# A change to a kernel

A Trainium2 kernel in raw Bass. Each change is traced through the code before it is run; then its result is given, and at the end why.

## The inputs

From the reference program:

~~~python
kernel_name = 'mk_perceiver_d1_seqx_r4_f44c73'
~~~

The reference program's inputs, by name, type and shape:

~~~text
x: float32 [16, 64, 512]
ctx_512: float32 [16, 1601, 128]
L0_xattn_Wq: float32 [512, 512]
L0_xattn_Wkv_expand: float32 [1024, 128]
L0_xattn_Wout: float32 [512, 512]
L0_attn_q_a_w: float32 [192, 512]
L0_attn_q_a_ln_w: float32 [192]
L0_attn_q_b_w: float32 [5120, 192]
L0_attn_kv_a_w: float32 [192, 512]
L0_attn_kv_a_ln_w: float32 [128]
L0_attn_kv_b_w: float32 [5120, 128]
L0_attn_o_w: float32 [512, 1280]
L0_ffn_gate_w: float32 [64, 512]
L0_ffn_gate_up_proj: float32 [64, 512, 384]
L0_ffn_down_proj: float32 [64, 192, 512]
L0_ffn_shared_gate_w: float32 [384, 512]
L0_ffn_shared_up_w: float32 [384, 512]
L0_ffn_shared_down_w: float32 [512, 384]
~~~

## The kernel

This version passes the check below. Parts that the changes do not touch are left out, as marked.

~~~python
from contextlib import ExitStack
import numpy as np
import concourse.bass as bass
from concourse import mybir
B, SQ, D = 16, 64, 512
TOK = B * SQ
P = 128
NT = TOK // P
KD = D // P
XH, XD, XL = 16, 32, 128
MH, DN, DR, DV = 20, 192, 64, 64
QR, KL = 192, 128
E, TOPK, CAP, FI = 64, 6, 128, 192
SI = 2 * FI
H3 = FI // 3
R = 4
ROWS = TOK + CAP
NEG = -1.0e30
FLOOR = -3.0e38
C_ID, C_MASK, C_BEFORE, C_IOTA, C_ONES = 0, 128, 256, 384, 512
C_COS, C_SIN, C_TOK = 640, 704, 768
C_SPARE, C_EPS5, C_EPS6, C_HEAD, C_COLS = 776, 777, 778, 779, 784
def constant_table():
# ... lines 24 to 36 left out
    c[:, C_COS:C_COS + DR] = np.tile(cos, (2, 1))
    c[:, C_SIN:C_SIN + DR] = np.tile(sin, (2, 1))
# ... lines 39 to 44 left out
def attend(units, between):
    o = []
    for u in range(len(units) + 3):
        if u < len(units):
            o.append(("S",) + units[u])
        o.extend(between.get(u, []))
        for lag, kind in ((1, "R"), (2, "T"), (3, "A")):
            if 0 <= u - lag < len(units):
                o.append((kind,) + units[u - lag])
    return o
def job(t, *names):
    return [("job", n, t) for n in names]
def keys(t, *groups):
    return [("K", ("A", g), t) for g in groups]
def second_and_next(t, cross=True, start=True):
    b = [(("B", k), t) for k in range(MH // 4)]
    a = [(("A", k), t + 1) for k in range(XH // 4)]
# ... lines 62 to 93 left out
        o += job(t + 1, "x2T")
    o += job(t, "o2") + [("stat", "ln3", t)]
    o += job(t + 2, "k") + keys(t + 2, 0, 1) if start else job(t, "u01" if cross else "d3")
    if cross:
        o += job(t + 1, "a")
    o.append(("norm", "ln3", t))
    if start:
        o += job(t + 2, "q")
    elif cross:
        o += job(t, "u02")
    return o + job(t, "x3T")
def last_steps(t):
    o = job(t, "gl1", "g10", "gt1") + [("exps", 1, t)] + job(t, "g11", "g12") + [("top", 1, t)] + job(t, "u10", "u11")
    o += [("rank", None, t)] + job(t, "u12", "d4") + [("slots", k, t) for k in range(NT)] + [("turn", None, t)]
    return o + job(t, "d5", "d6", "d7")
def first_steps():
    o = [("stat", "ln1", 0), ("norm", "ln1", 0), ("ctx", "ctx", 0)] + job(0, "v", "k") + keys(0, 0, 1) + job(0, "xT", "q")
    o += [("stat", "ln1", 1), ("norm", "ln1", 1)]
    o += attend([(("A", k), 0) for k in range(XH // 4)],
                {1: keys(0, 2), 2: [("ctx", "ctx", 1)] + keys(0, 3) + job(0, "M0"), 3: job(0, "M1"), 4: job(0, "M2"), 5: job(0, "M3")})
    o += job(0, "M4", "M5", "M6", "M7")
    o += job(1, "xT", "v") + job(0, "o") + [("stat", "ln2", 0), ("norm", "ln2", 0)] + job(0, "x2T", "M8")
    return o + job(1, "k") + keys(1, 0, 1) + job(0, "a") + job(1, "q") + job(0, "M9")
O2_BEGIN = 6
REPEATS = 3
FIRST = first_steps()
LOOP = second_and_next(0) + second_and_next(1)
LAST = second_and_next(6, start=False) + second_and_next(7, cross=False, start=False) + last_steps(7)
ALL = FIRST + [(k, n, t + 2 * i) for i in range(REPEATS) for k, n, t in LOOP] + LAST
NTH = {kind: {(n, t): c for c, (n, t) in enumerate((n, t) for k, n, t in ALL if k == kind)} for kind in ("job", "S")}
PER_LOOP = {kind: sum(k == kind for k, _, _ in LOOP) for kind in ("job", "S")}
NJOBS, NUNITS = len(NTH["job"]), len(NTH["S"])
assert PER_LOOP["job"] % 2 == 0 and PER_LOOP["S"] % 6 == 0
def nth(kind, name, i, t):
    if type(i) is int:
        return NTH[kind][name, t + 2 * i]
    n = [NTH[kind][name, t + 2 * k] - k * PER_LOOP[kind] for k in range(REPEATS)]
    assert min(n) == max(n), (name, t, n)
    return n[0]
def build(nc, x, ctxT, consts, wqT, wkvT, woutT, waT, lnq, lnkv, wqb, wqrT, wkb, wvbT, woT,
          gateT, gate_up, down, sgT, suT, sdT, out):
    fp32, u32 = mybir.dt.float32, mybir.dt.uint32
    ALU, ACT, AX = mybir.AluOpType, mybir.ActivationFunctionType, mybir.AxisListType
    hold = ExitStack()
    with hold:
        x3n_rows = nc.dram_tensor("x3n_rows", [ROWS, D], fp32).ap()
        sums = [nc.dram_tensor(f"sums{k}", [ROWS, D], fp32).ap() for k in range(2)]
        def sb(name, shape, dt=fp32):
            return hold.enter_context(nc.sbuf_tensor(name, shape, dt))
        cst = sb("cst", [P, C_COLS])
# ... lines 144 to 146 left out
        ARENA = 43700
        arena = sb("arena", [P, ARENA])
        used = [0]
        def take(*shape):
            n = int(np.prod(shape))
            v = arena[:, used[0]:used[0] + n]
            used[0] += n
            assert used[0] <= ARENA, used
            if len(shape) == 2:
                v = v.rearrange("p (a b) -> p a b", b=shape[1])
            elif len(shape) == 3:
                v = v.rearrange("p (a b c) -> p a b c", b=shape[1], c=shape[2])
            return v
# ... lines 160 to 174 left out
        mark = used[0]
        wqb0, wqb1, wkb0, wkb1 = take(MH, QR), take(MH, QR), take(MH, KL), take(MH, KL)
        end_attention = used[0]
        used[0] = mark
        WoT, v2, qr, c2T, ql = take(MH // 2, D), take(MH * DV), take(MH // 2, P), take(MH // 2, P), take(MH, P)
        qc0, qc1, klT = take(P), take(P), take(P)
        assert used[0] <= end_attention
        used[0] = 0
        WgT, WsgT, WsuT = take(KD, E), take(KD, SI), take(KD, SI)
        assert used[0] <= dead_at_last_two
        used[0] = dead_at_last_two
        WsdT = take(SI // P, D)
        assert used[0] <= dead_at_last_two + KD * D
        lgT, lg, ex = take(TOK), take(NT, E), take(NT, E)
        top_w, top_i, top_f = take(NT, 8), take(NT, 8).bitcast(u32), take(NT, 8)
        choice, chosen_by = take(NT * TOPK, E), take(NT, E)
        hid_second = take(SI // P, 512)
        assert used[0] <= dead_at_last_tile
        used[0] = dead_at_last_tile
        wgu, wd0, wd1 = take(R, KD, 2 * FI), take(R, D), take(R, D)
        gx, gxT, eo = take(R, D), take(2, D), take(R, D)
        silu_e, hid_e = take(2, 3 * P), take(2, 2 * P)
        idx_w = take(2, E)
        spare = take(E)
        gather_rows, add_rows = take(R).bitcast(u32), take(R).bitcast(u32)
        row_of = take(E).bitcast(u32)
        before, rank_of = take(NT, E), take(NT * TOPK)
        mark = used[0]
        hot = take(NT * TOPK, P)
        used[0] = mark
        scratch = take(NT * TOPK, E)
        used[0] = mark + NT * TOPK * P
        odd_sums = arena[:, used[0]:used[0] + NT * D].rearrange("p (a b) -> p a b", b=D)
        pair = take(NT * TOPK, 2, E)
        LN = ("ln1", "ln2", "ln3")
        stat = small[:, 0:6]
        mv = {n: small[:, 6 + 2 * k:8 + 2 * k] for k, n in enumerate(LN)}
        std = {n: small[:, 12 + k:13 + k] for k, n in enumerate(LN)}
        rstd = {n: small[:, 15 + k:16 + k] for k, n in enumerate(LN)}
        ss, rms, rrms = (small[:, 18 + 2 * k:20 + 2 * k] for k in range(3))
        lnq0, lnq1, lnk = small[:, 26:27], small[:, 27:28], small[:, 28:29]
        mx, nmx, den, rden = (sb(n, [P, 3, 4]) for n in ("mx", "nmx", "den", "rden"))
        mx8, sum8, rsum8 = small[:, 32:40], small[:, 40:48], small[:, 48:56]
        ident, mask = cst[:, C_ID:C_ID + P], cst[:, C_MASK:C_MASK + P]
        eps5, eps6 = cst[:, C_EPS5:C_EPS5 + 1], cst[:, C_EPS6:C_EPS6 + 1]
        def bank_pair(name):
            return [hold.enter_context(nc.psum_tensor(f"{name}{k}", [P, 512], fp32)) for k in range(2)]
        job_bank, s_bank, t_bank, a_bank = (bank_pair(n) for n in ("job_bank", "s_bank", "t_bank", "a_bank"))
        PER = {}
        def sem(name, per=0):
            s = hold.enter_context(nc.semaphore(name))
            PER[name] = per
            return s, name
        def at(s, i, k):
            return i * PER[s[1]] + k
        def tiles(i, t):
            return i * 2 + (t + 1)
        def units(name, i, t, behind=0):
            n = nth("S", name, i, t) + 1 - behind
            return n if type(i) is int else i * PER_LOOP["S"] + n
        def wait_unit(eng, s, name, i, t, behind=0):
            if nth("S", name, i, t) + 1 > behind:
                eng.wait_ge(s[0], units(name, i, t, behind))
# ... lines 238 to 241 left out
        copied = [sem(f"copied{k}") for k in range(2)]
# ... lines 243 to 251 left out
        dve_chain = sem("dve_chain")
        rows_stored = sem("rows_stored")
        rows_gone = sem("rows_gone")
        zeros_stored = sem("zeros_stored")
        def bank_of(i, name, t):
            return job_bank[nth("job", name, i, t) % 2]
        def jobs(i, n):
            return n // 2 + 1 if type(i) is int else i * (PER_LOOP["job"] // 2) + (n // 2 + 1)
        def wait_filled(eng, i, name, t):
            n = nth("job", name, i, t)
            eng.wait_ge(filled[n % 2][0], jobs(i, n))
        def wait_copied(eng, i, *names, free_for=None):
            latest = {}
            if free_for is not None:
                n = nth("job", free_for[0], i, free_for[1]) - 2
                latest[n % 2] = n
            for name, t in names:
                n = nth("job", name, i, t)
                latest[n % 2] = max(n, latest.get(n % 2, n))
            for slot, n in sorted(latest.items()):
                if n >= 0:
                    eng.wait_ge(copied[slot][0], jobs(i, n))
        JOBS_IN = [(NJOBS + 1) // 2, NJOBS // 2]
        def residual(i, t):
            return x_all[:, t] if type(i) is int else x_all[:, bass.ds(i * 2 + t, 1), :].rearrange("p o d -> p (o d)")
        def tokens(i, t):
            return slice(t * P, (t + 1) * P) if type(i) is int else bass.ds(i * (2 * P) + t * P, P)
        def all_steps(eng, do):
            for kind, name, t in FIRST:
                do(0, kind, name, t)
            with eng.Fori(0, REPEATS) as i:
                for kind, name, t in LOOP:
                    do(i, kind, name, t)
            for kind, name, t in LAST:
                do(0, kind, name, t)
        lg_exp, choice_ready = sem("lg_exp"), sem("choice_ready")
        before_ready, pos_filled = sem("before_ready"), sem("pos_filled")
        pair_ready, hot_ready = sem("pair_ready"), sem("hot_ready")
        table_filled, table_copied, table_turned = sem("table_filled"), sem("table_copied"), sem("table_turned")
        rows_known = sem("rows_known")
        pool_chain = sem("pool_chain")
        sums_stored = sem("sums_stored")
        w_loaded = [sem(f"w_loaded{r}", 64) for r in range(R)]
        gx_loaded = [sem(f"gx_loaded{r}", 16) for r in range(R)]
        gx_turned, gxT_copied = sem("gx_turned", R), sem("gxT_copied", R)
        gu_filled, silu_done, hid_ready = sem("gu_filled", R), sem("silu_done", R), sem("hid_ready", R)
        rows_copied = sem("rows_copied")
        eo_filled, eo_ready = sem("eo_filled", R), sem("eo_ready", R)
        added = [sem(f"added{k}", 8 * R) for k in range(2)]
# ... lines 301 to 306 left out
        def _(sp):
            sp.sem_inc(rows_gone[0], 1)
            xt = x.rearrange("(t p) d -> p t d", p=P)
            sp.dma_start(cst[:], consts).then_inc(loaded["consts"][0], 16)
            sp.dma_start(x_all[:, 0], xt[:, 0]).then_inc(loaded["x0"][0], 16)
            sp.dma_start(ctxT_all[:, 0:2 * P], ctxT[:, 0:2 * P]).then_inc(loaded["ctx0"][0], 16)
# ... lines 313 to 332 left out
            def load_expert(i, r):
                e = i * R + r
                sp.dma_start(wgu[:, r], gate_up[bass.ds(e, 1)].rearrange("o (k p) n -> p (o k) n", p=P)).then_inc(w_loaded[r][0], 16)
                rows = down[bass.ds(e, 1)].rearrange("o (f m) n -> m (o f) n", m=3)
                for m in range(3):
                    dst = wd1[0:H3, r] if m == 2 else wd0[m * H3:(m + 1) * H3, r]
                    sp.dma_start(dst, rows[m]).then_inc(w_loaded[r][0], 16)
# ... lines 340 to 382 left out
        def _(pool):
            def stand():
                nc.gpsimd.tensor_tensor(small[:, 61:62], eps5, eps5, ALU.add)
# ... lines 386 to 389 left out
            def step(i, kind, name, t):
# ... lines 391 to 397 left out
                elif kind == "K":
# ... lines 399 to 405 left out
                    nc.gpsimd.tensor_tensor(
                        kz[:, hg % 2], kT[:, hg].unsqueeze(1).to_broadcast([P, 4, P]),
                        cst[:, C_HEAD:C_HEAD + 4].unsqueeze(2).to_broadcast([P, 4, P]), ALU.mult).then_inc(kz_ready[0], 1)
                elif kind == "R":
                    n = nth("S", name, i, t)
                    wait_unit(pool, rden_ready, name, i, t)
                    nc.gpsimd.tensor_tensor(
                        probs[:, n % 3], probs[:, n % 3], rden[:, n % 3, :].unsqueeze(2).to_broadcast([P, 4, P]),
                        ALU.mult).then_inc(norm_done[0], 1)
                elif type(i) is int and (kind, name, t) in (("job", "x3T", NT - 1), ("top", 1, NT - 1)):
                    half = int(kind == "top")
                    if half == 0:
                        wait_copied(pool, 0, ("o2", t), ("x3T", t))
                    pool.wait_ge(choice_ready[0], half + 1)
                    for k in range(half * NT // 2, (half + 1) * NT // 2):
                        of = slice(k * TOPK, (k + 1) * TOPK)
                        nc.gpsimd.tensor_scalar(pair[:, of, 0], choice[:, of], cst[:, C_TOK + k:C_TOK + k + 1], None, ALU.mult)
                        nc.gpsimd.tensor_tensor(pair[:, of, 1], choice[:, of], top_w[:, k, 0:TOPK].unsqueeze(2).to_broadcast([P, TOPK, E]),
                                                ALU.mult).then_inc(pair_ready[0], 1)
            all_steps(pool, step)
            def rows_in_place(dst, e, n):
                nc.gpsimd.tensor_copy(dst, row_of[:, bass.ds(e, 1)]).then_inc(rows_copied[0], 1)
                pool.wait_ge(rows_copied[0], n + 1)
                stand()
            def gather(i, r, n):
                pool.wait_ge(gx_turned[0], i * R + (r + 1 - R))
                rows_in_place(gather_rows[:, r:r + 1], i * R + r, n)
                nc.gpsimd.indirect_dma_start(
                    gx[:, r], None, x3n_rows, bass.IndirectOffsetOnAxis(gather_rows[:, r:r + 1], 0)
                ).then_inc(gx_loaded[r][0], 16)
            def add(i, r, n):
                pool.wait_ge(eo_ready[0], at(eo_ready, i, r + 1))
                rows_in_place(add_rows[:, r:r + 1], i * R + r, n)
                nc.gpsimd.indirect_dma_start(
                    sums[r % 2], bass.IndirectOffsetOnAxis(add_rows[:, r:r + 1], 0), eo[:, r], None,
                    compute_op=ALU.add).then_inc(added[r % 2][0], 16)
            pool.wait_ge(rows_known[0], 1)
            pool.wait_ge(zeros_stored[0], 16 * (2 + ROWS // P))
# ... lines 444 to 448 left out
            pool.wait_ge(sums_stored[0], 32)
            def adds(i, last=False):
                for r in range(R):
                    if not last:
                        gather(i + 1, r, i * 2 * R + 2 * r)
                    if type(i) is not int or i * R + r >= 2:
                        pool.wait_ge(added[r % 2][0], at(added[r % 2], i, 16 * (r // 2)))
                    add(i, r, i * 2 * R + (r if last else 2 * r + 1))
# ... lines 457 to 461 left out
        def _(act):
            act.wait_ge(loaded["consts"][0], 16)
            def step(i, kind, name, t):
                def to(dst, src=None):
                    wait_filled(act, i, name, t)
                    n = nth("job", name, i, t)
                    return nc.scalar.copy(dst, job_bank[n % 2][:, :] if src is None else src).then_inc(copied[n % 2][0], 1)
                def flat(v):
                    return v.rearrange("p a b -> p (a b)")
                if kind == "stat":
                    act.wait_ge(ln_var[name][0], tiles(i, t))
                    nc.scalar.activation(std[name], mv[name][:, 1:2], ACT.Sqrt, bias=eps5).then_inc(ln_std[name][0], 1)
                elif kind == "S":
                    n, scale = nth("S", name, i, t), (float(DN + DR) if name[0] == "B" else float(XD)) ** -0.5
                    wait_unit(act, masked_ready, name, i, t)
                    wait_unit(act, pT_ready, name, i, t, behind=3)
                    for j in range(4):
                        last = nc.scalar.activation(
# ... lines 480 to 482 left out
                elif kind == "A":
                    n, hg = nth("S", name, i, t), name[1]
                    wait_unit(act, av_ready, name, i, t)
                    if name[0] == "B":
                        last = nc.scalar.copy(c2T[:, 2 * hg:2 * hg + 2], a_bank[n % 2][:, 0:2 * P].rearrange("p (a b) -> p a b", b=P))
# ... lines 488 to 490 left out
                elif kind == "job":
                    if name[0] == "M":
                        n, m = nth("job", name, i, t), int(name[1])
                        bank = job_bank[n % 2][:, :].rearrange("p (a b c) -> p a b c", a=2, c=P)
                        wait_filled(act, i, name, t)
                        nc.scalar.copy(M0[:, 2 * m:2 * m + 2], bank[:, 0])
                        nc.scalar.copy(M1[0:QR - P, 2 * m:2 * m + 2], bank[0:QR - P, 1]).then_inc(copied[n % 2][0], 1)
                    elif name == "k":
                        to(flat(kT))
                    elif name == "x2T":
                        to(flat(x2T))
                    elif name == "a":
                        bank = bank_of(i, name, t)
                        wait_filled(act, i, name, t)
                        nc.scalar.activation(junk[:, 0:QR], bank[:, 0:QR], ACT.Square, accum_out=ss[:, 0:1])
                        nc.scalar.activation(junk[:, QR:QR + KL], bank[:, QR:QR + KL], ACT.Square, accum_out=ss[:, 1:2]).then_inc(rms_sum[0], 1)
                        act.wait_ge(rms_sum[0], tiles(i, t))
                        nc.scalar.activation(rms[:, 0:1], ss[:, 0:1], ACT.Sqrt, bias=eps6, scale=1.0 / QR)
                        nc.scalar.activation(rms[:, 1:2], ss[:, 1:2], ACT.Sqrt, bias=eps6, scale=1.0 / KL).then_inc(rms_std[0], 1)
                    elif name[0:2] == "gl":
                        h = int(name[2])
                        to(lgT[0:E, h * 512:(h + 1) * 512], bank_of(i, name, t)[0:E, :])
                    elif name[0] == "g" and name[1] != "t":
                        wait_filled(act, i, name, t)
                        n = nth("job", name, i, t)
                        hid = (hid_first, hid_second)[int(name[1])]
                        nc.scalar.activation(hid[:, int(name[2])], job_bank[n % 2][:, :], ACT.Silu).then_inc(copied[n % 2][0], 1)
                    elif name in ("v2_0", "v2_1"):
                        m = int(name[3])
                        to(v2[:, m * 512:(m + 1) * 512])
                    elif name[0] == "r":
                        m = int(name[1])
                        w = min(4, MH // 2 - 4 * m)
                        to(flat(qr[:, 4 * m:4 * m + w]), bank_of(i, name, t)[:, 0:w * P])
                    elif name[0] == "l" and int(name[1]) % 2 == 0:
                        m = int(name[1])
                        to(flat(ql[:, 4 * m:4 * m + 4]))
                    elif name == "x3T":
                        to(x3nT[:, :, tokens(i, t)], bank_of(i, name, t)[:, :].rearrange("p (k t) -> p k t", t=P))
                elif kind == "exps":
                    of = slice(name * NT // 2, (name + 1) * NT // 2)
                    wait_copied(act, i, (f"gt{name}", t))
                    nc.scalar.activation(ex[:, of], lg[:, of], ACT.Exp).then_inc(lg_exp[0], 1)
                elif kind == "turn":
                    act.wait_ge(table_filled[0], 1)
                    nc.scalar.copy(silu_e[:, 0, 0:P], a_bank[1][:, 0:P]).then_inc(table_copied[0], 1)
            all_steps(act, step)
            def turned(i, r):
                i, r = i + r // R, r % R
                act.wait_ge(gx_turned[0], at(gx_turned, i, r + 1))
                if type(i) is not int or i * R + r >= 2:
                    act.wait_ge(gu_filled[0], i * R + (r - 1))
                nc.scalar.copy(gxT[:, r % 2], t_bank[r % 2][:, :]).then_inc(gxT_copied[0], 1)
            def experts(i):
                for r in range(R):
                    if type(i) is not int or i * R + r + 1 < E:
                        turned(i, r + 1)
                    act.wait_ge(gu_filled[0], at(gu_filled, i, r + 1))
                    if type(i) is not int or i * R + r >= 2:
                        act.wait_ge(hid_ready[0], i * R + (r - 1))
                    nc.scalar.activation(silu_e[0:H3, r % 2], s_bank[r % 2][0:H3, 0:3 * P], ACT.Silu).then_inc(silu_done[0], 1)
            act.wait_ge(table_turned[0], 1)
            turned(0, 0)
            experts(0)
# ... lines 555 to 558 left out
        def _(dve):
            for n in ("consts", "x0"):
                dve.wait_ge(loaded[n][0], 16)
            def links_of(kind, name):
                return 2 if (kind, name) == ("job", "a") else int(kind in ("stat", "norm", "S"))
            links = [0]
            LINKS_PER_LOOP = sum(links_of(k, n) for k, n, _ in LOOP)
            FIRST_LINKS = sum(links_of(k, n) for k, n, _ in FIRST)
            scale_of = {"A": float(XD) ** -0.5, "B": float(DN + DR) ** -0.5}
            def step(i, kind, name, t):
                in_loop = type(i) is not int
                def chained(ins):
                    links[0] += 1
                    ins.then_inc(dve_chain[0], 1)
                    dve.wait_ge(dve_chain[0], i * LINKS_PER_LOOP + links[0] if in_loop else links[0])
                def stand():
                    if in_loop:
                        k = 59 if kind == "S" else 60
                        nc.vector.memset(small[:, k:k + 1], 0.0)
                def to(dst, src=None):
                    wait_filled(dve, i, name, t)
                    n = nth("job", name, i, t)
                    nc.vector.tensor_copy(dst, job_bank[n % 2][:, :] if src is None else src).then_inc(copied[n % 2][0], 1)
                def flat(v):
                    return v.rearrange("p a b -> p (a b)")
# ... lines 584 to 590 left out
                elif kind == "norm":
# ... lines 592 to 596 left out
                    nc.vector.tensor_scalar(dst, residual(i, t), mv[name][:, 0:1], rstd[name],
                                            ALU.subtract, ALU.mult).then_inc(ln_done[name][0], 1)
                elif kind == "S":
                    n = nth("S", name, i, t)
# ... lines 601 to 606 left out
                    chained(last)
                    nc.vector.tensor_scalar(nmx[:, n % 3], mx[:, n % 3], -scale_of[name[0]], None, ALU.mult).then_inc(masked_ready[0], 1)
                elif kind == "R":
                    n = nth("S", name, i, t)
# ... lines 611 to 617 left out
                elif kind == "job":
# ... lines 619 to 623 left out
                    elif name == "xT":
                        to(flat(xnT))
                    elif name == "q":
                        to(flat(qT))
                    elif name[0] == "l" and int(name[1]) % 2 == 1:
                        m = int(name[1])
                        to(flat(ql[:, 4 * m:4 * m + 4]))
                    elif name[0] == "u":
                        hid, m = (hid_first, hid_second)[int(name[1])], int(name[2])
                        wait_copied(dve, i, (f"g{name[1:]}", t))
                        wait_filled(dve, i, name, t)
                        nc.vector.tensor_tensor(hid[:, m], hid[:, m], bank[:, :], ALU.mult).then_inc(copied[slot][0], 1)
                    elif name[0:2] == "gt":
                        h = int(name[2])
                        of = slice(h * NT // 2, (h + 1) * NT // 2)
                        logits = bank[:, 0:NT // 2 * E].rearrange("p (t e) -> p t e", e=E)
                        wait_filled(dve, i, name, t)
                        chained(nc.vector.tensor_reduce(mx8[:, of], logits, AX.X, ALU.max))
                        nc.vector.tensor_tensor(lg[:, of], logits, mx8[:, of].unsqueeze(2).to_broadcast([P, NT // 2, E]),
                                                ALU.subtract).then_inc(copied[slot][0], 1)
                    elif name[0] == "d":
                        m = int(name[1])
                        wait_filled(dve, i, name, t)
                        nc.vector.tensor_tensor(x_all[:, m], x_all[:, m], bank[:, :], ALU.add).then_inc(copied[slot][0], 1)
                    elif name in ("o", "o2"):
                        wait_filled(dve, i, name, t)
                        nc.vector.tensor_tensor(residual(i, t), residual(i, t), bank[:, :], ALU.add).then_inc(copied[slot][0], 1)
                    elif name == "a":
                        kr = bank[:, QR + KL:QR + KL + DR]
# ... lines 653 to 661 left out
                        nc.vector.tensor_scalar(an[:, 0:QR], bank[:, 0:QR], rrms[:, 0:1], None, ALU.mult)
                        nc.vector.tensor_scalar(an[:, QR:QR + KL], bank[:, QR:QR + KL], rrms[:, 1:2], None, ALU.mult).then_inc(copied[slot][0], 1)
                    elif name == "aT":
                        wait_filled(dve, i, name, t)
# ... lines 666 to 668 left out
                        nc.vector.tensor_copy(krz[0:DR, 0], bank[0:DR, 3 * P:4 * P])
                        nc.vector.tensor_copy(krz[DR:2 * DR, 1], bank[DR:2 * DR, 3 * P:4 * P]).then_inc(copied[slot][0], 1)
                elif kind == "top":
                    half = range(name * NT // 2, (name + 1) * NT // 2)
# ... lines 673 to 680 left out
                    for k in half:
                        last = nc.vector.max_index(top_i[:, k], top_w[:, k], lg[:, k])
                    chained(last)
                    chained(nc.vector.tensor_copy(top_f[:, of], top_i[:, of]))
                    for k in half:
                        last = nc.vector.tensor_tensor(
                            choice[:, k * TOPK:(k + 1) * TOPK], cst[:, C_IOTA:C_IOTA + E].unsqueeze(1).to_broadcast([P, TOPK, E]),
                            top_f[:, k, 0:TOPK].unsqueeze(2).to_broadcast([P, TOPK, E]), ALU.is_equal)
                    last.then_inc(choice_ready[0], 1)
                    dve.wait_ge(choice_ready[0], name + 1)
                    chained(nc.vector.tensor_reduce(chosen_by[:, of], choice[:, half.start * TOPK:half.stop * TOPK].rearrange(
                        "p (t k) e -> p t e k", k=TOPK), AX.X, ALU.add))
                    if name == 1:
                        chained(nc.vector.memset(before[:, 0], 0.0))
                        for k in range(1, NT):
                            last = nc.vector.tensor_tensor(before[:, k], before[:, k - 1], chosen_by[:, k - 1], ALU.add)
                            if k < NT - 1:
                                chained(last)
                        last.then_inc(before_ready[0], 1)
                elif kind == "rank":
                    dve.wait_ge(pos_filled[0], 1)
                    for k in range(NT):
                        last = nc.vector.tensor_tensor(
                            scratch[:, k * TOPK:(k + 1) * TOPK], choice[:, k * TOPK:(k + 1) * TOPK],
                            a_bank[0][:, k * E:(k + 1) * E].unsqueeze(1).to_broadcast([P, TOPK, E]), ALU.mult)
                    chained(last)
                    chained(nc.vector.tensor_reduce(rank_of, scratch, AX.X, ALU.add))
                elif kind == "slots":
                    for n in range(name * TOPK, (name + 1) * TOPK):
                        last = nc.vector.tensor_scalar(hot[:, n], cst[:, C_IOTA:C_IOTA + P], rank_of[:, n:n + 1], None, ALU.is_equal)
                    last.then_inc(hot_ready[0], 1)
                elif kind == "turn":
                    dve.wait_ge(table_turned[0], 1)
                    chained(nc.vector.tensor_copy(idx_w.rearrange("p a b -> p (a b)"), a_bank[1][:, P:2 * P]))
                    chained(nc.vector.tensor_scalar(spare, idx_w[:, 0], 0.0, cst[:, C_SPARE:C_SPARE + 1], ALU.is_equal, ALU.mult))
                    nc.vector.scalar_tensor_tensor(row_of, idx_w[:, 0], -1.0, spare, ALU.add, ALU.add).then_inc(rows_known[0], 1)
            for kind, name, t in FIRST:
                if (kind, name, t) == ("stat", "ln1", 1):
                    dve.wait_ge(loaded["x1"][0], 16)
                step(0, kind, name, t)
# ... lines 721 to 730 left out
            def expert(i, r):
                dve.wait_ge(silu_done[0], at(silu_done, i, r + 1))
                dve.wait_ge(eo_filled[0], i * R + max(r - 1, 0) if type(i) is int and i == 0 else i * R + (r - 1))
                g = silu_e[0:H3, r % 2].rearrange("p (m t) -> p m t", t=P)
                u = s_bank[r % 2][H3:2 * H3, 0:3 * P].rearrange("p (m t) -> p m t", t=P)
                nc.vector.tensor_tensor(hid_e[0:H3, r % 2].rearrange("p (m t) -> p m t", t=P), g[:, 0:3:2], u[:, 0:3:2], ALU.mult)
                nc.vector.tensor_tensor(hid_e[H3:2 * H3, r % 2, 0:P], g[:, 1], u[:, 1], ALU.mult).then_inc(hid_ready[0], 1)
            def output(i, r):
                dve.wait_ge(eo_filled[0], at(eo_filled, i, r + 1))
                if not (type(i) is int and i == 0):
                    dve.wait_ge(added[r % 2][0], at(added[r % 2], i, 16 * (r // 2 + 1 - R // 2)))
                e = i * R + r
                w = idx_w[:, 1, bass.ds(e, 1)] if type(i) is not int else idx_w[:, 1, e:e + 1]
                nc.vector.tensor_scalar(eo[:, r], job_bank[r % 2][:, :], w, None, ALU.mult).then_inc(eo_ready[0], 1)
            for r in range(R):
                expert(0, r)
# ... lines 747 to 753 left out
            for t in range(NT):
                dve.wait_ge(even_loaded[t // (NT // 2)][0], 16)
                dve.wait_ge(odd_loaded[t][0], 16)
                nc.vector.tensor_tensor(x_all[:, t], x_all[:, t], odd_sums[:, t], ALU.add).then_inc(out_ready[0], 1)
        @block.tensor
        def _(pe):
            mm = nc.tensor.matmul
            met = set()
            def loads(*names):
                for n in names:
                    if n not in met:
                        met.add(n)
                        pe.wait_ge(loaded[n][0], 16 * (4 if n[:3] == "qkb" else 1))
            def job(i, name, t):
                n = nth("job", name, i, t)
                bank, slot = job_bank[n % 2], n % 2
                def ready(*names):
                    wait_copied(pe, i, *((m, t) for m in names), free_for=(name, t))
                if name[0] == "M":
# ... lines 773 to 810 left out
                    ready("x2T")
                    for k in range(KD):
                        last = mm(bank[:, 0:QR + KL + DR], x2T[:, k], WaT[:, k], start=k == 0, stop=k == KD - 1)
                elif name == "aT":
                    ready("a")
                    for c, (f, w) in enumerate(((0, P), (P, QR - P), (QR, KL), (QR + KL, 2 * DR))):
                        last = nc.tensor.transpose(bank[0:w, c * P:(c + 1) * P], an[:, f:f + w], ident)
                elif name[0:2] == "v2":
                    f = 512 * int(name[3])
                    w = min(512, MH * DV - f)
                    ready("aT")
                    last = mm(bank[:, 0:w], klT, WvbT[:, f:f + w], start=True, stop=True)
                elif name[0] == "r":
                    ready("aT")
                    for m in range(4 * int(name[1]), min(4 * int(name[1]) + 4, MH // 2)):
                        o = bank[:, m % 4 * P:(m % 4 + 1) * P]
                        mm(o, WqrT0[:, m * P:(m + 1) * P], qc0, start=True, stop=False)
                        last = mm(o, WqrT1[0:QR - P, m * P:(m + 1) * P], qc1[0:QR - P], start=False, stop=True)
                elif name[0] == "l":
                    ready("aT")
                    for j in range(4):
                        h, o = 4 * int(name[1]) + j, bank[:, j * P:(j + 1) * P]
                        mm(o, M0[:, h], qc0, start=True, stop=False)
                        last = mm(o, M1[0:QR - P, h], qc1[0:QR - P], start=False, stop=True)
                elif name == "o2":
                    wait_unit(pe, av_copied, ("B", MH // 4 - 1), i, t)
                    for k in range(O2_BEGIN, MH // 2):
                        last = mm(bank[:, :], c2T[:, k], WoT[:, k], start=False, stop=k == MH // 2 - 1)
                elif name[0:2] == "gl":
                    loads("gate")
                    h = int(name[2])
                    ready(*(("x3T",) if h == 1 else ()))
                    for k in range(KD):
                        last = mm(bank[0:E, :], WgT[:, k], x3nT[:, k, h * 512:(h + 1) * 512], start=k == 0, stop=k == KD - 1)
                elif name[0:2] == "gt":
                    h = int(name[2])
                    ready(f"gl{h}")
                    for k in range(NT // 2):
                        last = nc.tensor.transpose(bank[:, k * E:(k + 1) * E], lgT[0:E, h * 512 + k * P:h * 512 + (k + 1) * P], cst[0:E, C_ID:C_ID + E])
                elif name[0] in "gu":
                    loads("sg", "su")
                    ready()
                    h, m, w = int(name[1]), int(name[2]), WsgT if name[0] == "g" else WsuT
                    for k in range(KD):
                        last = mm(bank[:, :], w[:, k, m * P:(m + 1) * P], x3nT[:, k, h * 512:(h + 1) * 512], start=k == 0, stop=k == KD - 1)
                elif name[0] == "d":
                    loads("sd")
                    h, m = divmod(int(name[1]), NT // 2)
                    if m == 0:
                        wait_copied(pe, i, *((f"u{h}{k}", NT - 2 + h) for k in range(SI // P)))
                    ready()
                    for k in range(SI // P):
                        last = mm(bank[:, :], (hid_first, hid_second)[h][:, k, m * P:(m + 1) * P], WsdT[:, k], start=k == 0, stop=k == SI // P - 1)
                last.then_inc(filled[slot][0], 1)
            def step(i, kind, name, t):
                if kind == "job":
# ... lines 867 to 895 left out
                elif kind == "A":
# ... lines 897 to 900 left out
                        wait_copied(pe, i, ("v", t))
                    elif which == "B" and hg % 2 == 0:
                        wait_copied(pe, i, (f"v2_{hg // 2}", t))
                    for j in range(4):
                        h = 4 * hg + j
                        if which == "B":
                            o = a_bank[n % 2][DV * (j % 2):DV * (j % 2) + DV, j // 2 * P:j // 2 * P + P]
                            last = mm(o, v2[:, h * DV:(h + 1) * DV], probsT[:, n % 2, j], start=True, stop=True)
                        else:
                            last = mm(a_bank[n % 2][XD * j:XD * (j + 1), 0:P], v[:, t % 2, h * XD:(h + 1) * XD],
                                      probsT[:, n % 2, j], start=True, stop=True)
                    last.then_inc(av_ready[0], 1)
                elif kind == "rank":
                    pe.wait_ge(before_ready[0], 1)
                    pe.wait_ge(av_copied[0], NUNITS)
                    mm(a_bank[0][:, :], cst[:, C_BEFORE:C_BEFORE + P], chosen_by.rearrange("p t e -> p (t e)"), start=True, stop=False)
                    mm(a_bank[0][:, :], cst[:, C_ONES:C_ONES + P], before.rearrange("p t e -> p (t e)"), start=False, stop=True).then_inc(pos_filled[0], 1)
                elif kind == "slots":
                    pe.wait_ge(pair_ready[0], name + 1)
                    pe.wait_ge(hot_ready[0], name + 1)
                    for n in range(name * TOPK, (name + 1) * TOPK):
                        last = mm(a_bank[1][:, 0:P], pair[:, n].rearrange("p a e -> p (a e)"), hot[:, n], start=n == 0, stop=n == NT * TOPK - 1)
                    if name == NT - 1:
                        last.then_inc(table_filled[0], 1)
                elif kind == "turn":
                    pe.wait_ge(table_copied[0], 1)
                    nc.tensor.transpose(a_bank[1][:, P:2 * P], silu_e[:, 0, 0:P], ident).then_inc(table_turned[0], 1)
            pe.wait_ge(loaded["consts"][0], 16)
            for kind, name, t in FIRST:
                step(0, kind, name, t)
# ... lines 931 to 935 left out
            for kind, name, t in LAST:
                step(0, kind, name, t)
            def turn(i, r):
                i, r = i + r // R, r % R
                pe.wait_ge(gx_loaded[r][0], at(gx_loaded[r], i, 16))
                if type(i) is not int or i * R + r >= 2:
                    pe.wait_ge(gxT_copied[0], i * R + (r - 1))
                for k in range(KD):
                    last = nc.tensor.transpose(t_bank[r % 2][:, k * P:(k + 1) * P], gx[:, r, k * P:(k + 1) * P], ident)
                last.then_inc(gx_turned[0], 1)
            def gate_and_up(i, r):
                pe.wait_ge(w_loaded[r][0], at(w_loaded[r], i, 64))
                pe.wait_ge(gxT_copied[0], at(gxT_copied, i, r + 1))
                if type(i) is not int or i * R + r >= 2:
                    pe.wait_ge(hid_ready[0], i * R + (r - 1))
                w = wgu[:, r].rearrange("p k (f m) -> p k m f", m=3)
                for m in range(3):
                    for k in range(KD):
                        last = mm(s_bank[r % 2][:, m * P:(m + 1) * P], w[:, k, m],
                                  gxT[:, r % 2, k * P:(k + 1) * P], start=k == 0, stop=k == KD - 1)
                last.then_inc(gu_filled[0], 1)
            def down_product(i, r):
                if r < 0:
                    i, r = i - 1, r + R
                pe.wait_ge(hid_ready[0], at(hid_ready, i, r + 1))
                if type(i) is not int or i * R + r >= 2:
                    pe.wait_ge(eo_ready[0], i * R + (r - 1))
                mm(job_bank[r % 2][:, :], hid_e[:, r % 2, 0:P], wd0[:, r], start=True, stop=False)
                mm(job_bank[r % 2][:, :], hid_e[0:H3, r % 2, P:2 * P], wd1[0:H3, r], start=False, stop=True).then_inc(eo_filled[0], 1)
            def experts(i):
                for r in range(R):
                    if type(i) is not int or i * R + r + 1 < E:
                        turn(i, r + 1)
                    gate_and_up(i, r)
                    if type(i) is not int or i * R + r > 0:
                        down_product(i, r - 1)
            for k in range(2):
                pe.wait_ge(copied[k][0], JOBS_IN[k])
            pe.wait_ge(rows_known[0], 1)
            turn(0, 0)
# ... lines 976 to 980 left out
def kernel(x, ctx_512, L0_xattn_Wq, L0_xattn_Wkv_expand, L0_xattn_Wout, L0_attn_q_a_w, L0_attn_q_a_ln_w,
# ... lines 982 to 1003 left out
    aps = [nc.dram_tensor(k, v.shape, mybir.dt.from_np(v.dtype), kind="ExternalInput").ap() for k, v in arrays.items()]
    out = nc.dram_tensor("out", (TOK, D), mybir.dt.float32, kind="ExternalOutput").ap()
# ... lines 1006 to 1009 left out
~~~

## The check

Each version is built for the chip and then run in the instruction-level simulator with its race detector on. The run must end, and the outputs must be finite and agree with the reference within bounds. A version can fail by a data race, a semaphore race, a deadlock, NaN or inf, wrong values, a read of memory that it has not written, or a refusal by the build. The simulator fills memory that was never written with NaN and refuses most reads of bytes that still belong to an earlier tile.

## Change 1, to the kernel above

~~~diff
--- before.py
+++ after.py
@@ -103,8 +103,13 @@
         o += job(t, "u02")
     return o + job(t, "x3T")
 def last_steps(t):
-    o = job(t, "gl1", "g10", "gt1") + [("exps", 1, t)] + job(t, "g11", "g12") + [("top", 1, t)] + job(t, "u10", "u11")
-    o += [("rank", None, t)] + job(t, "u12", "d4") + [("slots", k, t) for k in range(NT)] + [("turn", None, t)]
+    def slots(*of):
+        return [("slots", k, t) for k in of]
+    def hot(*of):
+        return [("hot", k, t) for k in of]
+    o = job(t, "rk0", "gl1") + hot(0, 1, 2, 3) + job(t, "g10", "gt1") + [("exps", 1, t)] + job(t, "g11", "g12") + slots(0, 1)
+    o += [("top", 1, t)] + job(t, "u10") + slots(2, 3) + job(t, "rk1", "u11") + hot(4, 5) + job(t, "u12", "d4")
+    o += slots(4) + hot(6) + slots(5) + hot(7) + slots(6, 7) + [("turn", None, t)]
     return o + job(t, "d5", "d6", "d7")
 def first_steps():
     o = [("stat", "ln1", 0), ("norm", "ln1", 0), ("ctx", "ctx", 0)] + job(0, "v", "k") + keys(0, 0, 1) + job(0, "xT", "q")
@@ -185,11 +190,15 @@
         used[0] = dead_at_last_two
         WsdT = take(SI // P, D)
         assert used[0] <= dead_at_last_two + KD * D
-        lgT, lg, ex = take(TOK), take(NT, E), take(NT, E)
+        lgT, lg, ex = take(TOK // 2), take(NT, E), take(NT, E)
         top_w, top_i, top_f = take(NT, 8), take(NT, 8).bitcast(u32), take(NT, 8)
         choice, chosen_by = take(NT * TOPK, E), take(NT, E)
+        before, rank_of = take(NT, E), take(NT * TOPK)
+        mark = used[0]
         hid_second = take(SI // P, 512)
         assert used[0] <= dead_at_last_tile
+        used[0] = mark
+        picked_first = take(NT // 2 * TOPK, E)
         used[0] = dead_at_last_tile
         wgu, wd0, wd1 = take(R, KD, 2 * FI), take(R, D), take(R, D)
         gx, gxT, eo = take(R, D), take(2, D), take(R, D)
@@ -198,11 +207,10 @@
         spare = take(E)
         gather_rows, add_rows = take(R).bitcast(u32), take(R).bitcast(u32)
         row_of = take(E).bitcast(u32)
-        before, rank_of = take(NT, E), take(NT * TOPK)
         mark = used[0]
         hot = take(NT * TOPK, P)
-        used[0] = mark
-        scratch = take(NT * TOPK, E)
+        used[0] = mark + NT // 2 * TOPK * P
+        picked_second = take(NT // 2 * TOPK, E)
         used[0] = mark + NT * TOPK * P
         odd_sums = arena[:, used[0]:used[0] + NT * D].rearrange("p (a b) -> p a b", b=D)
         pair = take(NT * TOPK, 2, E)
@@ -285,7 +293,7 @@
             for kind, name, t in LAST:
                 do(0, kind, name, t)
         lg_exp, choice_ready = sem("lg_exp"), sem("choice_ready")
-        before_ready, pos_filled = sem("before_ready"), sem("pos_filled")
+        before_ready = sem("before_ready")
         pair_ready, hot_ready = sem("pair_ready"), sem("hot_ready")
         table_filled, table_copied, table_turned = sem("table_filled"), sem("table_copied"), sem("table_turned")
         rows_known = sem("rows_known")
@@ -509,16 +517,18 @@
                         nc.scalar.activation(rms[:, 1:2], ss[:, 1:2], ACT.Sqrt, bias=eps6, scale=1.0 / KL).then_inc(rms_std[0], 1)
                     elif name[0:2] == "gl":
                         h = int(name[2])
-                        to(lgT[0:E, h * 512:(h + 1) * 512], bank_of(i, name, t)[0:E, :])
+                        to(lgT[0:E], bank_of(i, name, t)[0:E, :])
                     elif name[0] == "g" and name[1] != "t":
                         wait_filled(act, i, name, t)
                         n = nth("job", name, i, t)
                         hid = (hid_first, hid_second)[int(name[1])]
+                        if name == "g10":
+                            act.wait_ge(hot_ready[0], 1)
                         nc.scalar.activation(hid[:, int(name[2])], job_bank[n % 2][:, :], ACT.Silu).then_inc(copied[n % 2][0], 1)
                     elif name in ("v2_0", "v2_1"):
                         m = int(name[3])
                         to(v2[:, m * 512:(m + 1) * 512])
-                    elif name[0] == "r":
+                    elif name[0] == "r" and name[1] != "k":
                         m = int(name[1])
                         w = min(4, MH // 2 - 4 * m)
                         to(flat(qr[:, 4 * m:4 * m + w]), bank_of(i, name, t)[:, 0:w * P])
@@ -633,6 +643,19 @@
                         wait_copied(dve, i, (f"g{name[1:]}", t))
                         wait_filled(dve, i, name, t)
                         nc.vector.tensor_tensor(hid[:, m], hid[:, m], bank[:, :], ALU.mult).then_inc(copied[slot][0], 1)
+                    elif name[0:2] == "rk":
+                        h = int(name[2])
+                        picked = (picked_first, picked_second)[h]
+                        wait_filled(dve, i, name, t)
+                        for k in range(NT // 2):
+                            n = h * NT // 2 + k
+                            last = nc.vector.tensor_tensor(
+                                picked[:, k * TOPK:(k + 1) * TOPK], choice[:, n * TOPK:(n + 1) * TOPK],
+                                bank[:, k * E:(k + 1) * E].unsqueeze(1).to_broadcast([P, TOPK, E]), ALU.mult)
+                        last.then_inc(copied[slot][0], 1)
+                        wait_copied(dve, i, (name, t))
+                        n = NT // 2 * TOPK
+                        chained(nc.vector.tensor_reduce(rank_of[:, h * n:(h + 1) * n], picked, AX.X, ALU.add))
                     elif name[0:2] == "gt":
                         h = int(name[2])
                         of = slice(h * NT // 2, (h + 1) * NT // 2)
@@ -690,22 +713,13 @@
                     dve.wait_ge(choice_ready[0], name + 1)
                     chained(nc.vector.tensor_reduce(chosen_by[:, of], choice[:, half.start * TOPK:half.stop * TOPK].rearrange(
                         "p (t k) e -> p t e k", k=TOPK), AX.X, ALU.add))
-                    if name == 1:
-                        chained(nc.vector.memset(before[:, 0], 0.0))
-                        for k in range(1, NT):
-                            last = nc.vector.tensor_tensor(before[:, k], before[:, k - 1], chosen_by[:, k - 1], ALU.add)
-                            if k < NT - 1:
-                                chained(last)
-                        last.then_inc(before_ready[0], 1)
-                elif kind == "rank":
-                    dve.wait_ge(pos_filled[0], 1)
-                    for k in range(NT):
-                        last = nc.vector.tensor_tensor(
-                            scratch[:, k * TOPK:(k + 1) * TOPK], choice[:, k * TOPK:(k + 1) * TOPK],
-                            a_bank[0][:, k * E:(k + 1) * E].unsqueeze(1).to_broadcast([P, TOPK, E]), ALU.mult)
-                    chained(last)
-                    chained(nc.vector.tensor_reduce(rank_of, scratch, AX.X, ALU.add))
-                elif kind == "slots":
+                    for k in half:
+                        last = nc.vector.memset(before[:, 0], 0.0) if k == 0 else nc.vector.tensor_tensor(
+                            before[:, k], before[:, k - 1], chosen_by[:, k - 1], ALU.add)
+                        if k < half.stop - 1:
+                            chained(last)
+                    last.then_inc(before_ready[0], 1)
+                elif kind == "hot":
                     for n in range(name * TOPK, (name + 1) * TOPK):
                         last = nc.vector.tensor_scalar(hot[:, n], cst[:, C_IOTA:C_IOTA + P], rank_of[:, n:n + 1], None, ALU.is_equal)
                     last.then_inc(hot_ready[0], 1)
@@ -820,7 +834,7 @@
                     w = min(512, MH * DV - f)
                     ready("aT")
                     last = mm(bank[:, 0:w], klT, WvbT[:, f:f + w], start=True, stop=True)
-                elif name[0] == "r":
+                elif name[0] == "r" and name[1] != "k":
                     ready("aT")
                     for m in range(4 * int(name[1]), min(4 * int(name[1]) + 4, MH // 2)):
                         o = bank[:, m % 4 * P:(m % 4 + 1) * P]
@@ -846,7 +860,15 @@
                     h = int(name[2])
                     ready(f"gl{h}")
                     for k in range(NT // 2):
-                        last = nc.tensor.transpose(bank[:, k * E:(k + 1) * E], lgT[0:E, h * 512 + k * P:h * 512 + (k + 1) * P], cst[0:E, C_ID:C_ID + E])
+                        last = nc.tensor.transpose(bank[:, k * E:(k + 1) * E], lgT[0:E, k * P:(k + 1) * P], cst[0:E, C_ID:C_ID + E])
+                elif name[0:2] == "rk":
+                    ready()
+                    h = int(name[2])
+                    pe.wait_ge(before_ready[0], h + 1)
+                    of = slice(h * NT // 2, (h + 1) * NT // 2)
+                    o = bank[:, 0:NT // 2 * E]
+                    mm(o, cst[:, C_BEFORE:C_BEFORE + P], chosen_by[:, of].rearrange("p t e -> p (t e)"), start=True, stop=False)
+                    last = mm(o, cst[:, C_ONES:C_ONES + P], before[:, of].rearrange("p t e -> p (t e)"), start=False, stop=True)
                 elif name[0] in "gu":
                     loads("sg", "su")
                     ready()
@@ -910,12 +932,8 @@
                             last = mm(a_bank[n % 2][XD * j:XD * (j + 1), 0:P], v[:, t % 2, h * XD:(h + 1) * XD],
                                       probsT[:, n % 2, j], start=True, stop=True)
                     last.then_inc(av_ready[0], 1)
-                elif kind == "rank":
-                    pe.wait_ge(before_ready[0], 1)
+                elif kind == "slots":
                     pe.wait_ge(av_copied[0], NUNITS)
-                    mm(a_bank[0][:, :], cst[:, C_BEFORE:C_BEFORE + P], chosen_by.rearrange("p t e -> p (t e)"), start=True, stop=False)
-                    mm(a_bank[0][:, :], cst[:, C_ONES:C_ONES + P], before.rearrange("p t e -> p (t e)"), start=False, stop=True).then_inc(pos_filled[0], 1)
-                elif kind == "slots":
                     pe.wait_ge(pair_ready[0], name + 1)
                     pe.wait_ge(hot_ready[0], name + 1)
                     for n in range(name * TOPK, (name + 1) * TOPK):
~~~

### Trace

1. Hunks in order.
- `last_steps`: adds jobs `rk0` and `rk1`, splits DVE kind `hot` from PE kind `slots`, drops `rank`.
- Arena: `lgT` goes from 1024 to 512 words; `before` and `rank_of` move below `dead_at_last_tile`; `picked_first` overlays `hid_second`; `picked_second` overlays part of `hot`; `scratch` goes.
- Semaphores: `pos_filled` goes.
- ACT: both `gl` jobs write `lgT[0:E]`; `g10` waits `hot_ready` 1; the `r` branch excludes `rk`.
- DVE: an `rk` branch; `before` is built in halves with `before_ready` raised twice; `slots` becomes `hot`.
- PE: an `rk` branch into `job_bank`; `gt` reads `lgT` without the half offset; `slots` takes over the `av_copied` wait.

2. Dispatch of the new names. Does any engine send "rk0" to a wrong branch? On PE and ACT, `name[0] == "r" and name[1] != "k"` now refuses it. PE's `name[0] in "gu"` and DVE's "l" and "u" tests do not match. The ACT chain matches nothing printed, so only DVE evacuates it. `hot` matches only DVE's branch and `slots` only PE's. Parts of `step` and `job` are left out; the printed branches send the names correctly.

3. Job numbering. The tail is rk0, gl1, g10, gt1, g11, g12, u10, rk1, u11, u12, d4, d5, d6, d7, relative 0 to 13. Banks alternate, and `free_for` waits for the job two back: gl1 on x3T, g10 on rk0, gt1 on gl1, g11 on g10, g12 on gt1, u10 on g11, rk1 on g12, u11 on u10, u12 on rk1, d4 on u11. `NJOBS` and `JOBS_IN` are computed, so both grow with the list. The loop list is untouched, so the even-count assert stands. Each slot's `copied` increments are serialized by these waits even though ACT and DVE both raise them.

4. Arena sums. `lgT` −512, `before` +512, `rank_of` +48: `hid_second` ends 48 words (192 bytes) higher, tested against `dead_at_last_tile`, whose definition is left out. `picked_first` is 24·64 = 1536 words and `hid_second` 3·512 = 1536, so both end alike. Above that mark 560 words are freed. Small growth against an unseen limit is no finding.

5. Are the relocated bytes dead when first written? The arrays from `lg` through `chosen_by` shift 512 words lower, inside bytes this group already held, and `before` lands exactly on the old `chosen_by` words, written in the same `top 0` step. `rank_of` and `picked_first` sit on old `hid_second` words plus 48. They are written after `wait_filled(dve, i, name, t)` for rk0, which follows every attention matmul on PE. The Trainium skill's TensorE page says matmuls start and complete in program order, so that semaphore covers PE's reads of the last tile.

6. `hot` written earlier than before. `hot(0)` now follows rk0 instead of the full rank. The same rk0 fill covers PE readers of attention data. ACT and Pool writes to buffers that PE consumed precede those matmuls, for instance via `wait_unit(pe, av_copied, ("B", MH // 4 - 1), i, t)` in `o2`. Any SP store reading those bytes is in omitted lines; no printed line places one there.

7. Single `lgT`. Can ACT's gl1 copy overwrite bytes that gt0's transposes still read? The copy waits for `filled` of gl1, whose matmuls come later on PE than gt0's transposes; in-order completion orders the read first. PE's gt1 then does `ready("gl1")` and reads `lgT[0:E, k*P:(k+1)*P]`, k = 0..3, columns 0 to 511. Shape fits.

8. `picked_first` against `hid_second`. DVE writes picked in four products, raises `copied` on the last, waits on it with `wait_copied(dve, i, (name, t))`, then reduces under `chained`, which waits for the reduce. Only then does `hot(0)` issue, and its last op makes `hot_ready` 1. ACT's g10 waits for that 1, and g11, g12 follow on ACT. The overlay is ordered in both directions.

9. `picked_second` starts at word 24·128 = 3072 of `hot` and covers 1536 words: slots n = 24..35, tiles 4 and 5. Before rk1 only `hot(0..3)`, n = 0..23, has been written, and PE reads only those in slots 0 to 3. `hot(4)` comes after the chained reduce. n reaches 24 in `rank_of[:, h*n:(h+1)*n]`, giving 0:24 and 24:48.

10. Prefix in halves. Half 0: memset of k=0 chained, k=1, 2 chained, k=3 raises `before_ready` to 1. Half 1, k=4, reads `before[:, 3]`, whose own increment, `before_ready`, DVE never waits for. The Trainium skill's VectorE page warns that same-engine read-after-write needs a semaphore. Is there one? Between the halves DVE runs rk0, whose `wait_filled` rests on PE's `pe.wait_ge(before_ready[0], h + 1)` with h = 0, so k=3's write is complete transitively. `chosen_by[:, 3]` was chained in top 0. Then 5, 6 are chained and 7 raises 2, which rk1 awaits.

11. Matmul rk: output 4·64 = 256 columns, one bank; operands `chosen_by[:, of]` and `before[:, of]` each 256 wide; start on the first, accumulate on the second. Columns are independent per tile and entry, so half results equal the old ones. DVE's product has one PSUM and one SBUF input, legal.

12. Removed waits: on PE, `rank` carried `before_ready` and `av_copied`. The first is in the rk branch, the second in `slots` ahead of the first `a_bank[1]` write. rk uses `job_bank`, so it does not need `av_copied`. `a_bank[1]` accumulates over n = 0..47, start only at n = 0; interleaved jobs write other banks, so no zero region clears its bits.

13. Deadlock walk. DVE: rk0, hot0-3, gt1, top1, u10, rk1, u11, hot4, hot5, u12, d4, hot6, hot7, turn. ACT: gl1, g10 (needs hot 0), exps1, g11, g12, turn. PE: slots 0, 1 need `hot_ready` 2 and `pair_ready` 2, which Pool's first half gives (4). top1 needs exps1, which needs gt1's copy; PE issues gt1 after gl1's copy and before slots. rk1 on PE needs `before_ready` 2 from top1, which does not need PE's later work. slots 4 needs hot 4, which follows u11, issued earlier on PE. d4 is filled before slots 4; DVE's hot6, hot7 follow d4, and slots 6, 7 follow them. No cycle appears. `hot_ready` rises in order 1..8 from DVE alone.

14. DVE `links` counts at build time, and the LAST list is unrolled, so the added `chained` calls number themselves; `LINKS_PER_LOOP` sees only LOOP.

15. Weighing: no fault is found on printed lines. The riskiest new access is ACT's g10 write over `picked_first`, closed by `act.wait_ge(hot_ready[0], 1)`; next is the `before[:, 3]` read, closed through rk0. Residual doubt lies in the unseen arena limit and unseen SP readers. The forecast is a pass.

Verdict before the run: it passes the check (chance of passing: 83 in 100).

### Result

The version passed the check.

## Why change 1 passed

A near version failed with a data race:

~~~text
RaceCondition: Single-core race (core 0)
WRITE(arena) without proper synchronization with prior op READ(arena) which is DVE instruction #1181, but this WRITE is only synchronized with DVE instructions through #1180.
Prior Instruction I-2406 : DVE TensorReduce wait:S[copied0]>=96 out=[dt.float32@arena_set+11584:[[43700, 128], [1, 24]]] in=[dt.float32@arena_set+11632:[[43700, 128], [64, 24], [1, 64]]] op=AluOpType.add axis=AxisListType.X  update:S[dve_chain]++1
[cut]
~~~

From that version to this one:

~~~diff
--- before.py
+++ after.py
@@ -523,4 +523,6 @@
                         n = nth("job", name, i, t)
                         hid = (hid_first, hid_second)[int(name[1])]
+                        if name == "g10":
+                            act.wait_ge(hot_ready[0], 1)
                         nc.scalar.activation(hid[:, int(name[2])], job_bank[n % 2][:, :], ACT.Silu).then_inc(copied[n % 2][0], 1)
                     elif name in ("v2_0", "v2_1"):
~~~

The change lays `picked_first` over `hid_second`: both begin at the mark set after `rank_of`, and each is 1536 words. ACT's `g10` job is the first to write `hid_second`, while DVE's `tensor_reduce` still reads `picked_first` into `rank_of`.

The bank wait is too early to protect that read. `rk0` and `g10` share job bank 0, so PE's `ready()` for `g10` waits on the `copied` increment. The last product raises that increment, before the reduce is issued. `act.wait_ge(hot_ready[0], 1)` closes the gap: the first `hot` follows the `chained` reduce on DVE.

The near version lacks exactly that line. Its message names a DVE TensorReduce that waits on `copied0` at 96, writes 24 words at 11584 and reads 24 by 64 words at 11632, which is 11584 plus 48. That is the `rk0` reduce. The refused write is ordered through DVE instruction #1180, likely the last product, but not through #1181, the reduce. The writer's own line is cut; it is likely `g10`'s activation into `hid[:, 0]`.

The rule, from the code and the message: a semaphore raised by one instruction does not cover a later reader of the same bytes.

The trace in hindsight. The forecast was right. Step 8 decided it: it traces product, `copied`, reduce, `chained`, `hot(0)` and then the wait in `g10`, and step 15 names that access as the riskiest. The near version's race is on those bytes.

Recounted: `hid_second` ends 48 words higher, 560 words are freed, `picked_second` covers n = 24 to 35, and the job list with its two-back waits holds. 

Steps 4, 5 and 6 rested partly on left-out lines (`dead_at_last_tile`, SP's code), and steps 2 and 14 on left-out parts of `step` and `job`. The pass settles, for the simulator, the arena limit and the doubt about unseen SP readers. Behaviour on the chip was not run.

To carry over. When a new scratch buffer shares bytes with a buffer that another engine writes next, check that the writer waits for the scratch's last reader. A semaphore raised when the scratch was filled, or when its PSUM bank was freed, does not cover that read.
